# A change to a kernel

A Trainium2 kernel in raw Bass. Each change is traced through the code before it is run; then its result is given, and at the end why.

## The inputs

From the reference program:

~~~python
kernel_name = 'mk_adj_preln_d2_adj_r2_81eb5b'
_drawn_inputs = setup_inputs
def setup_inputs(seed: int=0):
    np.random.seed(seed)
    _w = jnp.asarray
    def _rec_inputs():
        import jax
        import jax.numpy as jnp
        _gk = jax.random.key(seed)
        x = -0.0005207 + 1.001 * jax.random.normal(jax.random.fold_in(_gk, 1), (8192, 128), jnp.float32)
        _w = (1.0 + jnp.arange(8192, dtype=jnp.float32)) ** (-0.5)
        _w = _w / _w.mean()
        _pij = jnp.clip(0.000488281 * _w[:, None] * _w[None, :], 0.0, 1.0)
        _a = jax.random.uniform(jax.random.fold_in(_gk, 2), (8192, 8192)) < _pij
        adj = _a.astype(jnp.int32)
        return (x, adj)
    x, adj = _rec_inputs()
    def _L0_gnn_setup():
        import jax, jax.numpy as jnp
        import numpy as np
        N = 4096
        D_IN = 128
        D_OUT = 128
        NEG_INF = -9000000000000000.0
        key = jax.random.key(seed)
        k1, k2, k3, k4 = jax.random.split(key, 4)
        node_features = jax.random.normal(k1, (N, D_IN), dtype=jnp.float32)
        adjacency_matrix = jax.random.randint(k2, (N, N), 0, 2, dtype=jnp.int32)
        W = jax.random.normal(k3, (D_OUT, D_IN), dtype=jnp.float32) / np.sqrt(D_IN)
        b_W = jnp.zeros((D_OUT,), dtype=jnp.float32)
        a_vec = jax.random.normal(k4, (2 * D_OUT,), dtype=jnp.float32) / np.sqrt(2 * D_OUT)
        b_a = jnp.zeros((1,), dtype=jnp.float32)
        return {'node_features': node_features, 'adjacency_matrix': adjacency_matrix, 'W': W, 'b_W': b_W, 'a_vec': a_vec, 'b_a': b_a}
    _L0_gnn_all = _L0_gnn_setup()
    _L0_gnn_in = {k: v for k, v in _L0_gnn_all.items() if k in ('W', 'b_W', 'a_vec', 'b_a')}
    del _L0_gnn_all
    def _L1_gnn_setup():
        import jax, jax.numpy as jnp
        import numpy as np
        N, F_IN, F_OUT = (4096, 128, 128)
        ALPHA = 0.2
        NEG = -9000000000000000.0
        key = jax.random.key(seed)
        k1, k2, k3, k4, k5 = jax.random.split(key, 5)
        h = jax.random.normal(k1, (N, F_IN), dtype=jnp.float32)
        adj = jax.random.randint(k2, (N, N), 0, 2, dtype=jnp.int32)
        W_w = jax.random.normal(k3, (F_IN, F_OUT), dtype=jnp.float32) / np.sqrt(F_IN)
        W_b = jax.random.normal(k4, (F_OUT,), dtype=jnp.float32) * 0.01
        a = jax.random.normal(k5, (2 * F_OUT, 1), dtype=jnp.float32) / np.sqrt(2 * F_OUT)
        return {'h': h, 'adj': adj, 'W_w': W_w, 'W_b': W_b, 'a': a}
    _L1_gnn_all = _L1_gnn_setup()
    _L1_gnn_in = {k: v for k, v in _L1_gnn_all.items() if k in ('W_w', 'W_b', 'a')}
    del _L1_gnn_all
    return {'x': x, 'adj': adj, 'L0_gnn_W': _L0_gnn_in['W'], 'L0_gnn_b_W': _L0_gnn_in['b_W'], 'L0_gnn_a_vec': _L0_gnn_in['a_vec'], 'L0_gnn_b_a': _L0_gnn_in['b_a'], 'L1_gnn_W_w': _L1_gnn_in['W_w'], 'L1_gnn_W_b': _L1_gnn_in['W_b'], 'L1_gnn_a': _L1_gnn_in['a']}
def setup_inputs(seed=0):
    import zlib
    import numpy as np
    out = dict(_drawn_inputs(seed))
    spreads = {'L0_gnn_b_W': (0.0, 0.1)}
    factors = {'L1_gnn_W_b': 6.954}
    for name, (base, spread) in spreads.items():
        noise = np.random.default_rng([zlib.crc32(name.encode()), seed]).standard_normal(out[name].shape)
        drawn = base * np.exp(spread * noise) if base else spread * noise
        out[name] = jnp.asarray(drawn.astype(out[name].dtype))
    for name, factor in factors.items():
        out[name] = (out[name] * factor).astype(out[name].dtype)
    return out
~~~

## The kernel

This version passes the check below. Parts that the changes do not touch are left out, as marked.

~~~python
import concourse.bass as bass
from concourse import mybir
from contextlib import ExitStack
import math
NODES = 8192
DIM = 128
LAYERS = 2
EPS = 1e-5
TILE = 128
TILES = NODES // TILE
QUADS = 4
QROWS = 32
SPAN = NODES // QUADS
RGROUPS = TILE // QROWS
BYTES = 4
BLOCKS = SPAN // (QROWS * BYTES)
CHUNKS = BLOCKS * BYTES
ONE = DIM
NEG_S, POS_T, LOG_B, LOG_D = DIM + 1, DIM + 2, DIM + 3, DIM + 4
EXT = DIM + 5
PART = DIM + 1
ROW = 2 * PART
KAPPA = 4.0
LEAK = 0.2
NO_EDGE = 9e15
MAX_T, MAX_S, MAX_W, MAX_B, MIN_W = 4.0, 32.0, 1.0, 128.0, 2.0 ** -6
LIMITS = [MAX_W, MAX_B, MAX_S, MAX_T]
EDGE_WORD = 0x20202020
LOW_Z_WORD = [0x10101010, 0x02020202]
SHIFT_G1 = [0, 3]
SHIFT_G2 = [1, 4]
KEEP_WORD = [0x30303030, 0x06060606]
VGROUPS = 4
PER_GROUP = BLOCKS // VGROUPS
X_GROUP = 16
X_HEAD = 8
HEAD = 4
TAIL = 62
NODE_STEP = 4
class Tile:
    def __init__(self, k, u=None, step=2):
        self.k, self.u, self.step = k, u, step
        self.p, self.p4 = k % 2, k % 4
        self.t = k if u is None else step * u + k
        self.n = k // 2 if u is None else step // 2 * u + k // 2
        self.n4 = k // 4 if u is None else u + k // 4
    def plus(self, d):
        return Tile(self.k + d, self.u, self.step)
    @property
    def exists(self):
        return self.u is not None or 0 <= self.k < TILES
    def wait_before(self, eng, sem, back):
        if self.u is not None or self.k - back >= 0:
            eng.wait_ge(sem, self.t - back + 1)
def sweep(eng, body, trail=0, step=2, head=HEAD):
    end = TILES - step
    for k in range(head):
        body(Tile(k))
    with eng.Fori(head // step, end // step) as u:
        for k in range(step):
            body(Tile(k, u, step))
    for k in range(end, TILES + trail):
        body(Tile(k))
def gat_kernel(nc, x, adj, w_0, b_w_0, a_vec_0, b_a_0, w_1, b_w_1, a_1, out):
    F32, F16, I8, I32, U32, FP8 = (mybir.dt.float32, mybir.dt.float16, mybir.dt.int8, mybir.dt.int32,
                                   mybir.dt.uint32, mybir.dt.float8e4)
    ALU, ACT, AX = mybir.AluOpType, mybir.ActivationFunctionType, mybir.AxisListType
    ds = bass.ds
    mask_dram = nc.dram_tensor("mask_bytes", (TILES // 2, 128, NODES), I8, kind="Internal").ap()
    rows_dram = [nc.dram_tensor(f"node_rows_{l}", (TILES, TILE, 2 * ROW), F16, kind="Internal").ap() for l in range(LAYERS)]
    st_dram = [nc.dram_tensor(f"neg_s_and_t_{l}", (2, NODES), F32, kind="Internal").ap() for l in range(LAYERS)]
    x1_dram = nc.dram_tensor("x_after_layer_0", (NODES, DIM), F32, kind="Internal").ap()
    with ExitStack() as ctx:
        def sb(name, shape, dt):
            return ctx.enter_context(nc.sbuf_tensor(name, shape, dt))
        def ps(name):
            return ctx.enter_context(nc.psum_tensor(name, [128, 512], F32))
        def sem(name):
            return ctx.enter_context(nc.semaphore(name))
        adj_sb = sb("adj_sb", [128, RGROUPS, SPAN], I32)
        sign_a = sb("sign_a", [128, 2, NODES], I8)
        sign_z = sb("sign_z", [128, 2, NODES], I8)
        pair_a = sb("pair_a", [128, NODES], I8)
        masks = sb("masks", [128, 2, 2, NODES], I8)
        g1, g2 = masks[:, 0, :, :], masks[:, 1, :, :]
        x_all = masks[:].rearrange("p m s c -> p (m s c)").bitcast(F32).rearrange("p (t d) -> p t d", d=DIM)
        picks = sign_z[:].rearrange("p s c -> p (s c)").bitcast(F32)
        pick_s = picks[:, 0:RGROUPS * 128].rearrange("p (r q) -> p r q", q=128)
        pick_t = picks[:, RGROUPS * 128:(RGROUPS + BLOCKS) * 128].rearrange("p (b q) -> p b q", q=128)
        t_row = sb("t_row", [128, SPAN], F32)
        node_rows = sb("node_rows", [128, CHUNKS, 2 * ROW], F16)
        nat = sb("nat", [128, 2 * TILES], F32)
        nat_t = sb("nat_t", [128, TILE], F32)
        neg_s = sb("neg_s", [128, TILES * RGROUPS], F32)
        coef_a = sb("coef_a", [128, TILES], F32)
        coef_c = sb("coef_c", [128, TILES], F32)
# ... lines 97 to 132 left out
        verdict = sb("verdict", [128, 2], F32)
        use_general = sb("use_general", [128, 1], I32)
        acc = [[ps(f"acc_{p}_{s}") for s in range(2)] for p in range(2)]
        ps_t = [ps(f"ps_t_{p}") for p in range(2)]
        t_banks = acc[0] + acc[1]
        ps_h = ps("ps_h")
        ps_mean = ps("ps_mean")
        weights_loaded, ident_ready, picks_ready = sem("weights_loaded"), sem("ident_ready"), sem("picks_ready")
        setup_pe, setup_dve = sem("setup_pe"), sem("setup_dve")
        x_head, x_rest, rows_free = sem("x_head"), sem("x_rest"), sem("rows_free")
        adj_loaded = [sem(f"adj_loaded_{r}") for r in range(RGROUPS)]
        cast_done = sem("cast_done")
        packed, pair_stored, pair_loaded = sem("packed"), sem("pair_stored"), sem("pair_loaded")
        class LayerSems:
            def __init__(self, l):
                self.zsign_act, self.zsign_dve = sem(f"zsign_act_{l}"), sem(f"zsign_dve_{l}")
                self.edge_bits, self.turned = sem(f"edge_bits_{l}"), sem(f"turned_{l}")
                self.g1_ready, self.g_ready = sem(f"g1_ready_{l}"), sem(f"g_ready_{l}")
                self.tile_summed = sem(f"tile_summed_{l}")
                self.part_a, self.part_ac, self.fin = sem(f"part_a_{l}"), sem(f"part_ac_{l}"), sem(f"fin_{l}")
                self.x_old = [sem(f"x_old_{l}_{p}") for p in range(2)]
                self.x_stored = [sem(f"x_stored_{l}_{p}") for p in range(2)]
                self.stats, self.mean_var = sem(f"stats_{l}"), sem(f"mean_var_{l}")
                self.centred, self.var_eps, self.rstd = sem(f"centred_{l}"), sem(f"var_eps_{l}"), sem(f"rstd_{l}")
                self.turned_ps, self.centred_t = sem(f"turned_ps_{l}"), sem(f"centred_t_{l}")
                self.h_raw, self.ext = sem(f"h_raw_{l}"), sem(f"ext_{l}")
                self.h_sum, self.h_mean, self.st_kept = sem(f"h_sum_{l}"), sem(f"h_mean_{l}"), sem(f"st_kept_{l}")
                self.b_and_d, self.high_b, self.high_d, self.low = \
                    sem(f"b_and_d_{l}"), sem(f"high_b_{l}"), sem(f"high_d_{l}"), sem(f"low_{l}")
                self.rows_stored = [sem(f"rows_stored_{l}_{p}") for p in range(4 - 2 * l)]
                self.nat_ps, self.nat_sb = sem(f"nat_ps_{l}"), sem(f"nat_sb_{l}")
                self.s_picked, self.t_picked = sem(f"s_picked_{l}"), sem(f"t_picked_{l}")
                self.t_row_dve, self.t_row_act = sem(f"t_row_dve_{l}"), sem(f"t_row_act_{l}")
                self.neg_s, self.mean_kept, self.coefs = sem(f"neg_s_{l}"), sem(f"mean_kept_{l}"), sem(f"coefs_{l}")
                self.rows_loaded = [sem(f"rows_loaded_{l}_{g}") for g in range(VGROUPS)]
        S = [LayerSems(l) for l in range(LAYERS)]
# ... lines 169 to 172 left out
        def row_slot(l, T):
            return (T.p4, T.n4) if l == 0 else (T.p, T.n)
        FIN = 6
        def x_of(l, T):
            return x_all[:, ds(T.t, 1), :].rearrange("p o d -> p (o d)") if l == 0 else x_new[:, T.p, :]
        fast_path = ctx.enter_context(ExitStack())
        block = fast_path.enter_context(nc.Block())
        @block.sync
        def _(sp):
            def load_adj(T, r):
                for a in range(QUADS):
                    sp.nop(nofuse=True)
                    sp.dma_start(adj_sb[QROWS * a:QROWS * (a + 1), r, :],
                                 adj[ds(T.t * TILE + QROWS * r, QROWS), SPAN * a:SPAN * (a + 1)]) \
                      .then_inc(adj_loaded[r], 16)
            def load_x_old(l, T):
                if T.u is not None or T.k >= 2:
                    sp.wait_ge(S[l].fin, FIN * (T.t - 1))
                sp.nop(nofuse=True)
                sp.dma_start(x_old[:, T.p, :], x_src[l][ds(T.t * TILE, TILE), :]).then_inc(S[l].x_old[T.p], 16)
            def store_x_new(l, T):
                sp.wait_ge(S[l].fin, FIN * (T.t + 1))
                sp.nop(nofuse=True)
                sp.dma_start(x_dst[l][ds(T.t * TILE, TILE), :], x_new[:, T.p, :]).then_inc(S[l].x_stored[T.p], 16)
            def store_rows(l, T):
                sp.wait_ge(S[l].low, T.t + 1)
                sp.nop(nofuse=True)
                slot, _ = row_slot(l, T)
                sp.dma_start(rows_dram[l][ds(T.t, 1), :, :].rearrange("o p r -> p (o r)"), row_parts[:, slot, :]) \
                  .then_inc(S[l].rows_stored[slot], 16)
            def load_rows(l, a, g):
                src = rows_dram[l][BLOCKS * a + PER_GROUP * g:BLOCKS * a + PER_GROUP * (g + 1), :, :]
                dst = node_rows[QROWS * a:QROWS * (a + 1), BYTES * PER_GROUP * g:BYTES * PER_GROUP * (g + 1), :]
                sp.dma_start(dst.rearrange("p (b k) r -> p b (k r)", k=BYTES),
                             src.rearrange("b (j k) r -> j b (k r)", k=BYTES)).then_inc(S[l].rows_loaded[g], 16)
            sp.dma_start(w_raw[0][:], w_0).then_inc(weights_loaded, 16)
            sp.dma_start(w_raw[1][:], w_1).then_inc(weights_loaded, 16)
            x_tiles = x.rearrange("(t m) d -> m t d", m=TILE)
            first = X_GROUP
            sp.dma_start(x_all[:, 0:first, :], x_tiles[:, 0:first, :]).then_inc(x_head, 16)
# ... lines 213 to 217 left out
                sp.dma_start(b_a_sb[:], b_a_0.partition_broadcast(128)).then_inc(weights_loaded, 16)
            def load_x_group(g):
                sp.dma_start(x_all[:, first * g:first * (g + 1), :], x_tiles[:, first * g:first * (g + 1), :]).then_inc(x_rest, 16)
            load_x_group(1)
            def load_quadrant(a):
                for p in range(4):
                    sp.wait_ge(S[0].rows_stored[p], 16 * BLOCKS // 4 * (a + 1))
                for g in range(VGROUPS):
                    load_rows(0, a, g)
            adj_after = [BLOCKS, 2 * BLOCKS, 2 * BLOCKS + 3, 3 * BLOCKS]
            for a in range(QUADS):
                for k in range(BLOCKS * a, BLOCKS * a + NODE_STEP):
                    store_rows(0, Tile(k))
                    if k in (0, 2):
                        load_x_group(2 + k // 2)
                    if k in adj_after:
                        load_adj(Tile(0), adj_after.index(k))
                if a:
                    load_quadrant(a - 1)
                with sp.Fori(BLOCKS // NODE_STEP * a + 1, BLOCKS // NODE_STEP * (a + 1)) as u:
                    for k in range(NODE_STEP):
                        store_rows(0, Tile(k, u, NODE_STEP))
            load_quadrant(QUADS - 1)
            load_x_old(0, Tile(0))
            load_x_old(0, Tile(1))
            def load_pair(T):
                T.wait_before(sp, S[1].edge_bits, 1)
                sp.nop(nofuse=True)
                sp.dma_start(pair_a[:], mask_dram[ds(T.n, 1), :, :].rearrange("o p c -> p (o c)")).then_inc(pair_loaded, 16)
            def layer_0_tile(T):
                if T.plus(1).exists:
                    for r in range(RGROUPS):
                        sp.wait_ge(cast_done, RGROUPS * T.t + r + 1)
                        load_adj(T.plus(1), r)
                if T.plus(-3).exists:
                    store_x_new(0, T.plus(-3))
                    load_x_old(0, T.plus(-1))
                if T.plus(-4).exists:
                    store_rows(1, T.plus(-4))
            sweep(sp, layer_0_tile)
            load_x_old(0, Tile(TILES - 1))
            def reload_rows(g):
                for a in range(QUADS):
                    if (a, g) != (QUADS - 1, VGROUPS - 1):
                        load_rows(1, a, g)
            store_rows(1, Tile(TILES - 4))
# ... lines 264 to 287 left out
            def layer_1_tile(T):
                if T.p == 1 and T.plus(1).exists:
                    load_pair(T.plus(1))
                if T.plus(-2).exists:
                    store_x_new(1, T.plus(-2))
                    load_x_old(1, T)
            for k in range(HEAD):
                layer_1_tile(Tile(k))
            with sp.Fori(HEAD // 2, TAIL // 2) as u:
                for k in range(2):
                    layer_1_tile(Tile(k, u))
# ... lines 299 to 305 left out
        def _(pool):
            pool.memset(minus_half[:], -0.5).then_inc(ident_ready, 1)
            pool.memset(averager[:], 1.0 / NODES).then_inc(ident_ready, 1)
            pool.memset(ident[:], 0.0).then_inc(ident_ready, 1)
            pool.wait_ge(ident_ready, 3)
            pool.affine_select(out=ident[:], in_=ident[:], compare_op=ALU.not_equal, fill=1.0, base=0,
                               pattern=[[-1, 128]], channel_multiplier=1).then_inc(ident_ready, 1)
            pool.wait_ge(ident_ready, 4)
            t_columns = ident[:, TILES:2 * TILES].rearrange("p (a b) -> p b a", a=QUADS)
            def build_picks():
                for r in range(RGROUPS):
                    pool.tensor_copy(pick_s[:, r, :].rearrange("p (a i) -> p a i", a=QUADS),
                                     ident[:, QROWS * r:QROWS * (r + 1)].unsqueeze(1).to_broadcast([128, QUADS, QROWS])) \
                        .then_inc(picks_ready, 1)
                for b in range(BLOCKS):
                    pool.tensor_copy(pick_t[:, b, :].rearrange("p (a i) -> p a i", a=QUADS),
                                     t_columns[:, b, :].unsqueeze(2).to_broadcast([128, QUADS, QROWS])).then_inc(picks_ready, 1)
            build_picks()
            nat_v = nat[:].rearrange("p (c t) -> p c t", c=2)
            def node_step(l, T):
                pool.wait_ge(S[l].var_eps, T.t + 1)
                T.wait_before(pool, S[l].ext, 2)
                pool.nop(nofuse=True)
                pool.tensor_tensor(rstd[:, T.p, :], var_eps[:, T.p, :], minus_half[:], ALU.pow).then_inc(S[l].rstd, 1)
            def node_rest(l, T):
                pool.wait_ge(S[l].ext, T.t + 1)
                if T.u is None and T.k == 0:
                    if l:
                        pool.wait_ge(S[0].h_mean, 1)
                    pool.tensor_copy(h_sum[:], ext[:, T.p, 0:DIM]).then_inc(S[l].h_sum, 1)
                else:
                    pool.wait_ge(S[l].h_sum, T.t)
                    pool.nop(nofuse=True)
                    pool.tensor_tensor(h_sum[:], h_sum[:], ext[:, T.p, 0:DIM], ALU.add).then_inc(S[l].h_sum, 1)
                pool.tensor_copy(nat_v[:, :, ds(T.t, 1)], ext[:, T.p, NEG_S:POS_T + 1].rearrange("p (c o) -> p c o", o=1)) \
                    .then_inc(S[l].st_kept, 1)
                if l == 0:
                    return
                pool.wait_ge(S[l].b_and_d, T.t + 1)
                slot, used = row_slot(l, T)
                if T.u is not None or used:
                    pool.wait_ge(S[l].rows_stored[slot], 16 * used)
                pool.nop(nofuse=True)
                pool.tensor_scalar(row_parts[:, slot, ROW:ROW + PART], ext[:, T.p, 0:PART], b_and_d[:, T.p, 1:2], 1.0,
                                   ALU.mult, ALU.mult).then_inc(S[l].high_d, 1)
            for l in range(LAYERS):
                if l:
                    pool.wait_ge(S[0].nat_ps, 1)
                    pool.wait_ge(S[0].coefs, 2)
                    pool.wait_ge(limits, n_limits)
                def body(T):
                    if l and T.u is None and T.k == TILES - 2:
                        pool.wait_ge(S[0].turned, TILES)
                        build_picks()
                    if T.exists:
                        node_step(l, T)
                    rest = T.plus(l - 1)
                    if rest.exists:
                        node_rest(l, rest)
                sweep(pool, body, trail=1 - l, step=[NODE_STEP, 2][l])
        @block.tensor
        def _(pe):
            pe.wait_ge(weights_loaded, 7 * 16)
            pe.wait_ge(ident_ready, 4)
            for l in range(LAYERS):
                pe.transpose(ps_t[l][:, 0:128], w_raw[l][:], ident[:]).then_inc(setup_pe, 1)
            pe.wait_ge(setup_dve, LAYERS)
            w_oi = [w_raw[0], w_tr[1]]
            for l in range(LAYERS):
# ... lines 375 to 378 left out
            def turn(l, T):
                pe.wait_ge(S[l].centred, T.t + 1)
                T.wait_before(pe, S[l].centred_t, 2)
                pe.transpose(ps_t[T.p][:, 0:DIM], centred[:, T.p, :], ident[:]).then_inc(S[l].turned_ps, 1)
            def project(l, T):
                pe.wait_ge(S[l].centred_t, T.t + 1)
                T.wait_before(pe, S[l].ext, 1)
                pe.matmul(ps_h[:, 0:EXT], centred_t[:, T.p, :], w_ext[l][:], start=True, stop=True).then_inc(S[l].h_raw, 1)
            def close_nodes(l):
                pe.wait_ge(S[l].st_kept, TILES)
                pe.wait_ge(S[l].centred_t, TILES)
                pe.transpose(ps_t[0][:, 0:128], nat[:], ident[:]).then_inc(S[l].nat_ps, 1)
                pe.wait_ge(picks_ready, (l + 1) * (RGROUPS + BLOCKS))
                for r in range(RGROUPS):
                    pe.matmul(ps_t[1][:, TILES * r:TILES * (r + 1)], pick_s[:, r, :], nat[:, 0:TILES], start=True, stop=True) \
                      .then_inc(S[l].s_picked, 1)
# ... lines 395 to 403 left out
            def first_nodes(T):
                if T.u is None and T.k == 0:
                    turn(0, T)
                    turn(0, T.plus(1))
                project(0, T)
                if T.plus(2).exists:
                    turn(0, T.plus(2))
# ... lines 411 to 413 left out
            for l in range(LAYERS):
                def tile(T):
# ... lines 416 to 421 left out
                    for c in range(CHUNKS):
                        if T.u is None and T.k == 0 and c % (CHUNKS // VGROUPS) == 0:
                            pe.wait_ge(S[l].rows_loaded[c // (CHUNKS // VGROUPS)], 16 * QUADS)
                        for s in range(2):
                            mm = pe.matmul(acc[T.p][s][:, 0:ROW], stationary[s][:, c // BYTES, c % BYTES, :],
# ... lines 427 to 455 left out
        def _(act):
            def node_copy(l, T):
                act.wait_ge(S[l].turned_ps, T.t + 1)
                T.wait_before(act, S[l].h_raw, 2)
                nc.scalar.copy(centred_t[:, T.p, :], ps_t[T.p][:, 0:DIM]).then_inc(S[l].centred_t, 1)
            def node_high(l, T):
# ... lines 462 to 465 left out
                slot, used = row_slot(l, T)
                if T.u is not None or used:
                    act.wait_ge(S[l].rows_stored[slot], 16 * used)
                nc.scalar.activation(b_and_d[:, T.p, :], ext[:, T.p, LOG_B:LOG_D + 1], ACT.Exp).then_inc(S[l].b_and_d, 1)
                act.wait_ge(S[l].b_and_d, T.t + 1)
                nc.scalar.activation(row_parts[:, slot, 0:PART], ext[:, T.p, 0:PART], ACT.Copy, scale=b_and_d[:, T.p, 0:1]) \
                  .then_inc(S[l].high_b, 1)
                if l == 0:
                    nc.scalar.activation(row_parts[:, slot, ROW:ROW + PART], ext[:, T.p, 0:PART], ACT.Copy,
                                         scale=b_and_d[:, T.p, 1:2]).then_inc(S[l].high_d, 1)
            def cast(T, r):
                if r == 0 and (T.u is not None or T.k >= 2):
                    act.wait_ge(S[0].edge_bits, T.t - 1)
                    act.wait_ge(packed, T.t - 1)
                act.wait_ge(adj_loaded[r], 16 * QUADS * (T.t + 1))
                nc.scalar.activation(sign_a[:, T.p, SPAN * r:SPAN * (r + 1)], adj_sb[:, r, :], ACT.Sign, scale=-1.0) \
                  .then_inc(cast_done, 1)
            def store_pair(T):
                act.wait_ge(packed, T.t + 1)
                act.nop(nofuse=True)
                act.dma_start(mask_dram[ds(T.n, 1), :, :].rearrange("o p c -> p (o c)"), pair_a[:]).then_inc(pair_stored, 16)
            def z_sign(l, T, r):
                if r == 0:
                    T.wait_before(act, S[l].turned, 2)
                nc.scalar.activation(sign_z[:, T.p, SPAN * r:SPAN * (r + 1)], t_row[:], ACT.Sign, scale=-1.0,
                                     bias=neg_s[:, ds(RGROUPS * T.t + r, 1)]).then_inc(S[l].zsign_act, 1)
            def part_one(l, T):
                act.wait_ge(S[l].tile_summed, T.t + 1)
                T.wait_before(act, S[l].part_ac, 2)
                nc.scalar.activation(part_a[:, T.p, :], acc[T.p][0][:, 0:ROW], ACT.Copy, scale=coef_a[:, ds(T.t, 1)]) \
                  .then_inc(S[l].part_a, 1)
            def keep_t(l):
# ... lines 498 to 505 left out
            def open_layer(l):
                act.wait_ge(S[l].st_kept, TILES)
                if l:
                    act.wait_ge(S[l - 1].part_ac, TILES)
                    act.wait_ge(S[l - 1].part_a, TILES)
                nc.scalar.activation(coef_a[:], nat[:, 0:TILES], ACT.Exp, scale=-1.0).then_inc(S[l].coefs, 1)
                nc.scalar.activation(coef_c[:], nat[:, 0:TILES], ACT.Exp, scale=-LEAK).then_inc(S[l].coefs, 1)
            def first_nodes(T):
                if T.u is None and T.k == 0:
                    node_copy(0, T)
                if T.plus(1).exists:
                    node_copy(0, T.plus(1))
                node_high(0, T)
                if T.u is None and T.k >= TILES - RGROUPS:
                    cast(Tile(0), T.k - (TILES - RGROUPS))
# ... lines 521 to 531 left out
            def layer_0_tile(T):
                before, done, ahead = T.plus(-2), T.plus(-1), T.plus(2)
                if done.exists:
                    part_one(0, done)
                if T.p == 1 and T.exists and (T.u is not None or T.k < TILES):
                    store_pair(T)
                if ahead.exists:
                    cast(ahead, 0)
                if before.exists:
                    node_copy(1, before)
                if ahead.exists:
                    z_sign(0, ahead, 0)
                    cast(ahead, 1)
                    z_sign(0, ahead, 1)
                    cast(ahead, 2)
                if before.exists:
                    node_high(1, before)
                if ahead.exists:
                    cast(ahead, 3)
# ... lines 551 to 559 left out
            def layer_1_tile(T):
                if T.plus(-1).exists:
                    part_one(1, T.plus(-1))
                if T.plus(2).exists:
                    for r in range(2):
                        z_sign(1, T.plus(2), r)
            sweep(act, layer_1_tile, trail=1)
        @block.vector
        def _(dve):
            def node_stats(l, T):
                if l:
                    dve.wait_ge(S[0].fin, FIN * (T.t + 1))
                T.wait_before(dve, S[l].mean_var, 2)
                nc.vector.bn_stats(stats[:, T.p, :], x_of(l, T)).then_inc(S[l].stats, 1)
            def node_mean(l, T):
                dve.wait_ge(S[l].stats, T.t + 1)
                T.wait_before(dve, S[l].centred, 2)
                T.wait_before(dve, S[l].var_eps, 2)
                dve.nop(nofuse=True)
                nc.vector.bn_aggr(mean_var[:, T.p, :], stats[:, T.p, :]).then_inc(S[l].mean_var, 1)
            def node_centre(l, T):
                dve.wait_ge(S[l].mean_var, T.t + 1)
                T.wait_before(dve, S[l].turned_ps, 2)
                nc.vector.tensor_scalar(centred[:, T.p, :], x_of(l, T), mean_var[:, T.p, 0:1], 0.0, ALU.subtract, ALU.max) \
                    .then_inc(S[l].centred, 1)
                T.wait_before(dve, S[l].rstd, 2)
                nc.vector.tensor_scalar(var_eps[:, T.p, :], mean_var[:, T.p, 1:2], EPS, None, ALU.add) \
                    .then_inc(S[l].var_eps, 1)
# ... lines 588 to 598 left out
            def step(ins):
                n_steps[0] += 1
                ins.then_inc(steps, 1)
            def settle():
                dve.wait_ge(steps, n_steps[0])
# ... lines 604 to 631 left out
            def node_ext(l, T):
# ... lines 633 to 639 left out
                nc.vector.scalar_tensor_tensor(out=ext[:, T.p, :], in0=ps_h[:, 0:EXT], scalar=rstd[:, T.p, 0:1],
                                               in1=bias[l][:], op0=ALU.mult, op1=ALU.add).then_inc(S[l].ext, 1)
            def node_low(l, T, s):
                dve.wait_ge([S[l].high_b, S[l].high_d][s], T.t + 1)
# ... lines 644 to 650 left out
            def z_sign(l, T, r):
                if T.u is None and T.k < 2 and l:
                    dve.wait_ge(S[l - 1].turned, TILES)
                T.wait_before(dve, S[l].turned, 2)
                nc.vector.tensor_scalar(sign_z[:, T.p, SPAN * r:SPAN * (r + 1)], t_row[:],
                                        neg_s[:, ds(RGROUPS * T.t + r, 1)], -1.0, ALU.is_gt, ALU.mult) \
                  .then_inc(S[l].zsign_dve, 1)
            def mask_bits(l, T):
                if l == 0:
                    dve.wait_ge(cast_done, RGROUPS * (T.t + 1))
                    edges = sign_a[:, T.p, :].bitcast(U32)
                else:
# ... lines 663 to 679 left out
            def turn_bits(l, T):
                dve.wait_ge(S[l].edge_bits, T.t + 1)
                if T.u is None and T.k < 2 and l:
                    dve.wait_ge(S[l - 1].tile_summed, TILES)
                T.wait_before(dve, S[l].tile_summed, 2)
                nc.vector.transpose(g2[:, T.p, :].bitcast(U32).rearrange("p (b r i) -> p r b i", r=RGROUPS, i=QROWS),
                                    sign_z[:, T.p, :].bitcast(U32).rearrange("p (r b i) -> p r b i", r=RGROUPS, i=QROWS)) \
                  .then_inc(S[l].turned, 1)
            def split_g1(l, T):
                dve.wait_ge(S[l].turned, T.t + 1)
                words = g2[:, T.p, :].bitcast(U32)
                nc.vector.tensor_scalar(g1[:, T.p, :].bitcast(U32), words, SHIFT_G1[T.p], EDGE_WORD,
                                        ALU.logical_shift_left, ALU.bitwise_and).then_inc(S[l].g1_ready, 1)
            def split_g2(l, T):
                words = g2[:, T.p, :].bitcast(U32)
                dve.wait_ge(S[l].g1_ready, T.t + 1)
                nc.vector.tensor_scalar(words, words, SHIFT_G2[T.p], EDGE_WORD,
                                        ALU.logical_shift_left, ALU.bitwise_and).then_inc(S[l].g_ready, 1)
            def finish_weigh(l, T):
                dve.wait_ge(S[l].part_a, T.t + 1)
                dve.wait_ge(S[l].tile_summed, T.t + 1)
                nc.vector.scalar_tensor_tensor(out=part_ac[:, T.p, :], in0=acc[T.p][1][:, 0:ROW], scalar=coef_c[:, ds(T.t, 1)],
                                               in1=part_a[:, T.p, :], op0=ALU.mult, op1=ALU.add).then_inc(S[l].part_ac, 1)
            def finish_join(l, T):
                dve.wait_ge(S[l].part_ac, T.t + 1)
                nc.vector.tensor_tensor(joined[:, T.p, :], part_ac[:, T.p, 0:PART], part_ac[:, T.p, PART:ROW], ALU.add) \
                    .then_inc(S[l].fin, 1)
            def finish_empty(l, T):
                dve.wait_ge(S[l].fin, FIN * T.t + 1)
                nc.vector.tensor_scalar(empty[:, T.p, :], joined[:, T.p, DIM:PART], 0.0, None, ALU.is_equal) \
                    .then_inc(S[l].fin, 1)
            def finish_mean(l, T):
                dve.wait_ge(S[l].fin, FIN * T.t + 2)
                nc.vector.tensor_tensor(den[:, T.p, :], joined[:, T.p, DIM:PART], empty[:, T.p, :], ALU.add) \
                    .then_inc(S[l].fin, 1)
                nc.vector.scalar_tensor_tensor(out=numer[:, T.p, :], in0=h_mean[:], scalar=empty[:, T.p, :],
                                               in1=joined[:, T.p, 0:DIM], op0=ALU.mult, op1=ALU.add).then_inc(S[l].fin, 1)
            def finish_divide(l, T):
                dve.wait_ge(S[l].fin, FIN * T.t + 3)
                nc.vector.reciprocal(rden[:, T.p, :], den[:, T.p, :]).then_inc(S[l].fin, 1)
            def finish_add(l, T):
# ... lines 721 to 728 left out
                nc.vector.scalar_tensor_tensor(out=x_new[:, T.p, :], in0=numer[:, T.p, :], scalar=rden[:, T.p, :],
                                               in1=x_old[:, T.p, :], op0=ALU.mult, op1=ALU.add).then_inc(S[l].fin, 1)
            n_limit_steps = [0]
            def limit_step(ins):
                n_limit_steps[0] += 1
                ins.then_inc(limits, 1)
                dve.wait_ge(limits, n_limit_steps[0])
            def keep_largest(l, k, values):
                limit_step(nc.vector.tensor_reduce(largest[:, n_limits * l + k:n_limits * l + k + 1], values, AX.X, ALU.max,
                                                   apply_absolute_value=True))
            def measure_layer(l):
                keep_largest(l, 0, w_ext[l][:, 0:DIM])
                keep_largest(l, 1, bias[l][:, 0:DIM])
                keep_largest(l, 2, nat[:, 0:TILES])
                keep_largest(l, 3, nat[:, TILES:2 * TILES])
            def mark_broken():
                for l in range(LAYERS):
                    for k in range(n_limits):
                        limit_step(nc.vector.memset(limit_row[:, n_limits * l + k:n_limits * l + k + 1], LIMITS[k]))
                    limit_step(nc.vector.tensor_scalar(broken[:, LAYERS * n_limits + l:LAYERS * n_limits + l + 1],
                                                       largest[:, n_limits * l:n_limits * l + 1], MIN_W, None, ALU.is_lt))
                nc.vector.tensor_tensor(broken[:, 0:LAYERS * n_limits], largest[:], limit_row[:], ALU.is_gt) \
                    .then_inc(broken_known, 1)
            def choose_path():
                dve.wait_ge(broken_counted, 1)
                counts = ps_mean[:, DIM:DIM + LAYERS * (n_limits + 1)]
                limit_step(nc.vector.tensor_reduce(verdict[:, 0:1], counts[:, 0:LAYERS * n_limits], AX.X, ALU.max))
                limit_step(nc.vector.tensor_reduce(verdict[:, 1:2], counts[:, LAYERS * n_limits:], AX.X, ALU.max))
                limit_step(nc.vector.tensor_scalar(verdict[:, 0:1], verdict[:, 0:1], 0.0, None, ALU.is_gt))
                limit_step(nc.vector.tensor_scalar(verdict[:, 1:2], verdict[:, 1:2], 128.0 / NODES, None, ALU.is_ge))
                nc.vector.tensor_tensor(use_general[:], verdict[:, 0:1], verdict[:, 1:2], ALU.max).then_inc(path_known, 1)
            def open_layer(l):
                dve.wait_ge(S[l].nat_ps, 1)
                if l:
                    dve.wait_ge(S[l - 1].t_picked, BLOCKS)
                    dve.wait_ge(S[l - 1].zsign_act, 2 * TILES)
                    dve.wait_ge(S[l - 1].zsign_dve, 2 * TILES)
                nc.vector.tensor_copy(nat_t[:], ps_t[0][:, 0:128]).then_inc(S[l].nat_sb, 1)
                dve.wait_ge(S[l].s_picked, RGROUPS)
                nc.vector.tensor_copy(neg_s[:].rearrange("p (t r) -> p r t", r=RGROUPS),
                                      ps_t[1][:, 0:RGROUPS * TILES].rearrange("p (r t) -> p r t", r=RGROUPS)) \
# ... lines 770 to 861 left out
            def __init__(self, l):
                self.x_loaded, self.x_normal, self.scaled = sem(f"gx_loaded_{l}"), sem(f"gx_normal_{l}"), sem(f"gx_scaled_{l}")
                self.node_steps, self.turned, self.copied = sem(f"gnode_steps_{l}"), sem(f"gturned_{l}"), sem(f"gcopied_{l}")
                self.projected, self.node_done = sem(f"gprojected_{l}"), sem(f"gnode_done_{l}")
                self.nat_turned, self.nat_copied = sem(f"gnat_turned_{l}"), sem(f"gnat_copied_{l}")
                self.st_stored, self.t_loaded = sem(f"gst_stored_{l}"), sem(f"gt_loaded_{l}")
                self.rows_loaded, self.row_steps = sem(f"grows_loaded_{l}"), sem(f"grow_steps_{l}")
                self.shifted, self.exp_done = sem(f"gshifted_{l}"), sem(f"gexp_done_{l}")
                self.p_turned, self.p_copied, self.p_used = sem(f"gp_turned_{l}"), sem(f"gp_copied_{l}"), sem(f"gp_used_{l}")
                self.x_done, self.x_stored = sem(f"gx_done_{l}"), sem(f"gx_stored_{l}")
        G = [GeneralSems(l) for l in range(LAYERS)]
        general_block = ctx.enter_context(nc.Block())
        def in_order(eng, counter, base, steps):
            done = [0]
            def step(ins):
                done[0] += 1
                assert done[0] <= steps
                ins.then_inc(counter, 1)
                eng.wait_ge(counter, base + done[0])
                eng.nop(nofuse=True)
            return step
        @general_block.sync
        def _(sp):
            with sp.If(sp.value_load(use_general[0:1, 0:1]) > 0):
                for l in range(LAYERS):
                    g = G[l]
                    with sp.Fori(0, TILES) as t:
                        sp.dma_start(x_old[:, 0, :], x_src[l][ds(t * TILE, TILE), :]).then_inc(g.x_loaded, 16)
                        sp.wait_ge(g.node_done, t + 1)
                        sp.nop(nofuse=True)
                    sp.wait_ge(g.nat_copied, 1)
                    sp.dma_start(st_dram[l].rearrange("c (t m) -> (c t) m", m=TILE), nat_t[:]).then_inc(g.st_stored, 16)
                    sp.wait_ge(g.st_stored, 16)
                    sp.dma_start(t_wide, st_dram[l][1, :].partition_broadcast(128)).then_inc(g.t_loaded, 16)
                    with sp.Fori(0, TILES) as t:
                        sp.dma_start(adj_rows, adj[ds(t * TILE, TILE), :]).then_inc(g.rows_loaded, 16)
                        sp.dma_start(x_old[:, 0, :], x_src[l][ds(t * TILE, TILE), :]).then_inc(g.rows_loaded, 16)
                        sp.wait_ge(g.x_done, t + 1)
                        sp.nop(nofuse=True)
                        sp.dma_start(x_dst[l][ds(t * TILE, TILE), :], x_new[:, 0, :]).then_inc(g.x_stored, 16)
                        sp.wait_ge(g.x_stored, 16 * t + 16)
                        sp.nop(nofuse=True)
        @general_block.gpsimd
        def _(pool):
            with pool.If(pool.value_load(use_general[0:1, 0:1]) > 0):
                for l in range(LAYERS):
                    with pool.Fori(0, TILES) as t:
                        pool.wait_ge(G[l].x_normal, t + 1)
                        pool.nop(nofuse=True)
                        pool.tensor_tensor(rstd[:, 0, :], var_eps[:, 0, :], minus_half[:], ALU.pow).then_inc(G[l].scaled, 1)
        @general_block.tensor
        def _(pe):
            with pe.If(pe.value_load(use_general[0:1, 0:1]) > 0):
                for l in range(LAYERS):
                    g = G[l]
                    with pe.Fori(0, TILES) as t:
                        pe.wait_ge(g.x_normal, t + 1)
                        pe.nop(nofuse=True)
                        pe.transpose(ps_t[0][:, 0:DIM], centred[:, 0, :], ident[:]).then_inc(g.turned, 1)
                        pe.wait_ge(g.copied, t + 1)
                        pe.nop(nofuse=True)
                        pe.matmul(ps_h[:, 0:EXT], centred_t[:, 0, :], w_ext[l][:], start=True, stop=True) \
                          .then_inc(g.projected, 1)
                        pe.wait_ge(g.node_done, t + 1)
                        pe.nop(nofuse=True)
                    pe.transpose(ps_t[0][:, 0:128], nat[:], ident[:]).then_inc(g.nat_turned, 1)
                    pe.wait_ge(g.nat_copied, 1)
                    with pe.Fori(0, TILES) as t:
                        pe.wait_ge(g.exp_done, t + 1)
                        pe.nop(nofuse=True)
                        for c in range(TILES):
                            pe.transpose(ps_t[0][:, 0:TILE], score[:, c * TILE:(c + 1) * TILE], ident[:]).then_inc(g.p_turned, 1)
                            pe.wait_ge(g.p_copied, TILES * t + c + 1)
                            pe.nop(nofuse=True)
                            pe.matmul(acc[0][0][:, 0:DIM], centred_t[:, 0, :], h_all[:, c, :],
                                      start=(c == 0), stop=(c == TILES - 1), skip_group_check=True).then_inc(g.p_used, 1)
                            pe.wait_ge(g.p_used, TILES * t + c + 1)
                            pe.nop(nofuse=True)
                        pe.wait_ge(g.x_done, t + 1)
                        pe.nop(nofuse=True)
        @general_block.scalar
        def _(act):
            with act.If(act.value_load(use_general[0:1, 0:1]) > 0):
                for l in range(LAYERS):
                    g = G[l]
                    with act.Fori(0, TILES) as t:
                        act.wait_ge(g.turned, t + 1)
                        act.nop(nofuse=True)
                        nc.scalar.copy(centred_t[:, 0, :], ps_t[0][:, 0:DIM]).then_inc(g.copied, 1)
                        act.wait_ge(g.node_done, t + 1)
                        act.nop(nofuse=True)
                    with act.Fori(0, TILES) as t:
                        act.wait_ge(g.shifted, t + 1)
                        act.nop(nofuse=True)
                        nc.scalar.activation(score, score, ACT.Exp).then_inc(g.exp_done, 1)
                        with act.Fori(0, TILES) as c:
                            act.wait_ge(g.p_turned, TILES * t + c + 1)
                            act.nop(nofuse=True)
                            nc.scalar.copy(centred_t[:, 0, :], ps_t[0][:, 0:TILE]).then_inc(g.p_copied, 1)
                            act.wait_ge(g.p_used, TILES * t + c + 1)
                            act.nop(nofuse=True)
        @general_block.vector
        def _(dve):
            node_steps, row_steps = 5, 7
            with dve.If(dve.value_load(use_general[0:1, 0:1]) > 0):
                for l in range(LAYERS):
                    g = G[l]
                    with dve.Fori(0, TILES) as t:
                        step = in_order(dve, g.node_steps, node_steps * t, node_steps)
                        dve.wait_ge(g.x_loaded, 16 * t + 16)
                        dve.nop(nofuse=True)
                        step(nc.vector.bn_stats(stats[:, 0, :], x_old[:, 0, :]))
                        step(nc.vector.bn_aggr(mean_var[:, 0, :], stats[:, 0, :]))
                        step(nc.vector.tensor_scalar(centred[:, 0, :], x_old[:, 0, :], mean_var[:, 0, 0:1], 0.0,
                                                     ALU.subtract, ALU.max))
                        nc.vector.tensor_scalar(var_eps[:, 0, :], mean_var[:, 0, 1:2], EPS, None, ALU.add).then_inc(g.x_normal, 1)
                        dve.wait_ge(g.scaled, t + 1)
                        dve.wait_ge(g.projected, t + 1)
                        dve.nop(nofuse=True)
                        step(nc.vector.scalar_tensor_tensor(out=ext[:, 0, :], in0=ps_h[:, 0:EXT], scalar=rstd[:, 0, :],
                                                            in1=bias[l][:], op0=ALU.mult, op1=ALU.add))
                        step(nc.vector.tensor_copy(nat[:].rearrange("p (c t) -> p c t", c=2)[:, :, ds(t, 1)],
                                                   ext[:, 0, NEG_S:POS_T + 1].rearrange("p (c o) -> p c o", o=1)))
                        nc.vector.tensor_copy(h_all[:, ds(t, 1), :].rearrange("p o d -> p (o d)"), ext[:, 0, 0:DIM]) \
                            .then_inc(g.node_done, 1)
                        dve.wait_ge(g.node_done, t + 1)
                        dve.nop(nofuse=True)
                    dve.wait_ge(g.nat_turned, 1)
                    nc.vector.tensor_copy(nat_t[:], ps_t[0][:, 0:128]).then_inc(g.nat_copied, 1)
                    dve.wait_ge(g.t_loaded, 16)
                    with dve.Fori(0, TILES) as t:
                        step = in_order(dve, g.row_steps, row_steps * t, row_steps)
                        dve.wait_ge(g.rows_loaded, 32 * t + 32)
                        dve.nop(nofuse=True)
                        step(nc.vector.tensor_scalar(score, t_wide, scalar_of[:, ds(t, 1)], None, ALU.subtract))
                        step(nc.vector.scalar_tensor_tensor(out=score, in0=score, scalar=LEAK, in1=score,
                                                            op0=ALU.mult, op1=ALU.max))
                        step(nc.vector.tensor_scalar(limit, adj_rows, 0.0, 2 * NO_EDGE, ALU.is_gt, ALU.mult))
                        step(nc.vector.scalar_tensor_tensor(out=score, in0=limit, scalar=-NO_EDGE, in1=score,
                                                            op0=ALU.add, op1=ALU.min))
                        step(nc.vector.tensor_reduce(row_max, score, AX.X, ALU.max))
                        nc.vector.tensor_scalar(score, score, row_max, None, ALU.subtract).then_inc(g.shifted, 1)
                        dve.wait_ge(g.exp_done, t + 1)
                        dve.nop(nofuse=True)
                        step(nc.vector.tensor_reduce(row_sum, score, AX.X, ALU.add))
                        step(nc.vector.reciprocal(row_scale, row_sum))
                        dve.wait_ge(g.p_used, TILES * t + TILES)
                        dve.nop(nofuse=True)
                        nc.vector.scalar_tensor_tensor(out=x_new[:, 0, :], in0=acc[0][0][:, 0:DIM], scalar=row_scale,
                                                       in1=x_old[:, 0, :], op0=ALU.mult, op1=ALU.add).then_inc(g.x_done, 1)
                        dve.wait_ge(g.x_done, t + 1)
                        dve.nop(nofuse=True)
_INS = ['x', 'adj', 'L0_gnn_W', 'L0_gnn_b_W', 'L0_gnn_a_vec', 'L0_gnn_b_a', 'L1_gnn_W_w', 'L1_gnn_W_b', 'L1_gnn_a']
def kernel(**inputs):
# ... lines 1016 to 1021 left out
    for name in _INS:
        a = _np.ascontiguousarray(inputs[name])
        arrays[f"in_{name}_dram"] = a
        args.append(nc.dram_tensor(f"in_{name}_dram", a.shape, _mybir.dt.from_np(a.dtype), kind="ExternalInput").ap())
    args.append(nc.dram_tensor("out_0_dram", (NODES, DIM), _mybir.dt.float32, kind="ExternalOutput").ap())
# ... lines 1027 to 1030 left out
~~~

## The check

Each version is built for the chip and then run in the instruction-level simulator with its race detector on. The run must end, and the outputs must be finite and agree with the reference within bounds. A version can fail by a data race, a semaphore race, a deadlock, NaN or inf, wrong values, a read of memory that it has not written, or a refusal by the build. The simulator fills memory that was never written with NaN and refuses most reads of bytes that still belong to an earlier tile. The race detector takes semaphore waits and drains, with what follows from them, as order. Queue order serves between TensorE's matmuls and transposes, except in the row-tile case below; on another engine it does not order a compute instruction's write after an earlier compute instruction's read, whatever the distance. It also counts as data races, when nothing orders them, two engines on one PSUM bank and 32-partition quadrant, reads included; two matmuls from different row tiles of one tiling mode into one bank and quadrant; and two Pool instructions in which different Q7 cores both read or both write the same 16 partitions, the cores being counted from each operand's start partition. A wait on an engine's compute instruction covers its earlier compute instructions. Most reads of SBUF or PSUM bytes last written under another tensor's name are refused, padding included.

## Change 1, to the kernel above

~~~diff
--- before.py
+++ after.py
@@ -37,6 +37,7 @@
 HEAD = 4
 TAIL = 62
 NODE_STEP = 4
+LOADS_AHEAD = 4
 class Tile:
     def __init__(self, k, u=None, step=2):
         self.k, self.u, self.step = k, u, step
@@ -52,8 +53,8 @@
     def wait_before(self, eng, sem, back):
         if self.u is not None or self.k - back >= 0:
             eng.wait_ge(sem, self.t - back + 1)
-def sweep(eng, body, trail=0, step=2, head=HEAD):
-    end = TILES - step
+def sweep(eng, body, trail=0, step=2, head=HEAD, tail=None):
+    end = TILES - (tail or step)
     for k in range(head):
         body(Tile(k))
     with eng.Fori(head // step, end // step) as u:
@@ -78,6 +79,7 @@
         def sem(name):
             return ctx.enter_context(nc.semaphore(name))
         adj_sb = sb("adj_sb", [128, RGROUPS, SPAN], I32)
+        adj_index = sb("adj_index", [128, 2, RGROUPS], I32)
         sign_a = sb("sign_a", [128, 2, NODES], I8)
         sign_z = sb("sign_z", [128, 2, NODES], I8)
         pair_a = sb("pair_a", [128, NODES], I8)
@@ -141,7 +143,7 @@
         setup_pe, setup_dve = sem("setup_pe"), sem("setup_dve")
         x_head, x_rest, rows_free = sem("x_head"), sem("x_rest"), sem("rows_free")
         adj_loaded = [sem(f"adj_loaded_{r}") for r in range(RGROUPS)]
-        cast_done = sem("cast_done")
+        cast_done, index_ready = sem("cast_done"), sem("index_ready")
         packed, pair_stored, pair_loaded = sem("packed"), sem("pair_stored"), sem("pair_loaded")
         class LayerSems:
             def __init__(self, l):
@@ -179,12 +181,6 @@
         block = fast_path.enter_context(nc.Block())
         @block.sync
         def _(sp):
-            def load_adj(T, r):
-                for a in range(QUADS):
-                    sp.nop(nofuse=True)
-                    sp.dma_start(adj_sb[QROWS * a:QROWS * (a + 1), r, :],
-                                 adj[ds(T.t * TILE + QROWS * r, QROWS), SPAN * a:SPAN * (a + 1)]) \
-                      .then_inc(adj_loaded[r], 16)
             def load_x_old(l, T):
                 if T.u is not None or T.k >= 2:
                     sp.wait_ge(S[l].fin, FIN * (T.t - 1))
@@ -224,14 +220,11 @@
                     sp.wait_ge(S[0].rows_stored[p], 16 * BLOCKS // 4 * (a + 1))
                 for g in range(VGROUPS):
                     load_rows(0, a, g)
-            adj_after = [BLOCKS, 2 * BLOCKS, 2 * BLOCKS + 3, 3 * BLOCKS]
             for a in range(QUADS):
                 for k in range(BLOCKS * a, BLOCKS * a + NODE_STEP):
                     store_rows(0, Tile(k))
                     if k in (0, 2):
                         load_x_group(2 + k // 2)
-                    if k in adj_after:
-                        load_adj(Tile(0), adj_after.index(k))
                 if a:
                     load_quadrant(a - 1)
                 with sp.Fori(BLOCKS // NODE_STEP * a + 1, BLOCKS // NODE_STEP * (a + 1)) as u:
@@ -245,10 +238,6 @@
                 sp.nop(nofuse=True)
                 sp.dma_start(pair_a[:], mask_dram[ds(T.n, 1), :, :].rearrange("o p c -> p (o c)")).then_inc(pair_loaded, 16)
             def layer_0_tile(T):
-                if T.plus(1).exists:
-                    for r in range(RGROUPS):
-                        sp.wait_ge(cast_done, RGROUPS * T.t + r + 1)
-                        load_adj(T.plus(1), r)
                 if T.plus(-3).exists:
                     store_x_new(0, T.plus(-3))
                     load_x_old(0, T.plus(-1))
@@ -321,6 +310,27 @@
                     pool.tensor_copy(pick_t[:, b, :].rearrange("p (a i) -> p a i", a=QUADS),
                                      t_columns[:, b, :].unsqueeze(2).to_broadcast([128, QUADS, QROWS])).then_inc(picks_ready, 1)
             build_picks()
+            pool.iota(adj_index[:].rearrange("p b r -> p (b r)"), pattern=[[QUADS * TILE, 2], [QUADS * QROWS, RGROUPS]], base=0,
+                      channel_multiplier=QUADS).then_inc(index_ready, 1)
+            pool.wait_ge(index_ready, 1)
+            for a in range(1, QUADS):
+                part = adj_index[QROWS * a:QROWS * (a + 1), :, :].rearrange("p b r -> p (b r)")
+                pool.tensor_scalar(part, part, float(a - QUADS * QROWS * a), 1.0, ALU.add, ALU.mult).then_inc(index_ready, 1)
+            adj_rows_of_2048 = adj.rearrange("n (a c) -> (n a) c", a=QUADS)
+            def load_adj(T):
+                pool.wait_ge(index_ready, QUADS + T.t)
+                for r in range(RGROUPS):
+                    if T.u is not None or T.k:
+                        pool.wait_ge(cast_done, RGROUPS * (T.t - 1) + r + 1)
+                    pool.nop(nofuse=True)
+                    pool.indirect_dma_start(out=adj_sb[:, r, :], out_offset=None, in_=adj_rows_of_2048,
+                                            in_offset=bass.IndirectOffsetOnAxis(ap=adj_index[:, T.p, r:r + 1], axis=0)) \
+                        .then_inc(adj_loaded[r], 16)
+                if T.u is None and T.k == 0:
+                    pool.engine_nop().then_inc(index_ready, 1)
+                else:
+                    pool.tensor_scalar(adj_index[:, 1 - T.p, :], adj_index[:, 1 - T.p, :], float(2 * QUADS * TILE), 1.0,
+                                       ALU.add, ALU.mult).then_inc(index_ready, 1)
             nat_v = nat[:].rearrange("p (c t) -> p c t", c=2)
             def node_step(l, T):
                 pool.wait_ge(S[l].var_eps, T.t + 1)
@@ -350,19 +360,26 @@
                                    ALU.mult, ALU.mult).then_inc(S[l].high_d, 1)
             for l in range(LAYERS):
                 if l:
+                    load_adj(Tile(1))
                     pool.wait_ge(S[0].nat_ps, 1)
                     pool.wait_ge(S[0].coefs, 2)
                     pool.wait_ge(limits, n_limits)
+                    for k in range(2, LOADS_AHEAD):
+                        load_adj(Tile(k))
                 def body(T):
                     if l and T.u is None and T.k == TILES - 2:
                         pool.wait_ge(S[0].turned, TILES)
                         build_picks()
+                    if l == 0 and T.u is None and T.k == HEAD - 1:
+                        load_adj(Tile(0))
+                    if l and T.plus(LOADS_AHEAD).exists:
+                        load_adj(T.plus(LOADS_AHEAD))
                     if T.exists:
                         node_step(l, T)
                     rest = T.plus(l - 1)
                     if rest.exists:
                         node_rest(l, rest)
-                sweep(pool, body, trail=1 - l, step=[NODE_STEP, 2][l])
+                sweep(pool, body, trail=1 - l, step=[NODE_STEP, 2][l], tail=[NODE_STEP, LOADS_AHEAD][l])
         @block.tensor
         def _(pe):
             pe.wait_ge(weights_loaded, 7 * 16)
@@ -477,7 +494,7 @@
                 if r == 0 and (T.u is not None or T.k >= 2):
                     act.wait_ge(S[0].edge_bits, T.t - 1)
                     act.wait_ge(packed, T.t - 1)
-                act.wait_ge(adj_loaded[r], 16 * QUADS * (T.t + 1))
+                act.wait_ge(adj_loaded[r], 16 * (T.t + 1))
                 nc.scalar.activation(sign_a[:, T.p, SPAN * r:SPAN * (r + 1)], adj_sb[:, r, :], ACT.Sign, scale=-1.0) \
                   .then_inc(cast_done, 1)
             def store_pair(T):
~~~

### Trace

1. Hunks in order.
- `LOADS_AHEAD = 4`: new constant.
- `sweep` gains `tail`; `end = TILES - (tail or step)`.
- New SBUF tensor `adj_index` [128, 2, 4] int32, 32 bytes a partition.
- New semaphore `index_ready`.
- SP `load_adj` removed, with `adj_after`, its prologue calls and the `cast_done` waits in SP `layer_0_tile`.
- Pool: `iota` into `adj_index`, three in-place `tensor_scalar` fixes on partitions 32a..32a+31, view `adj_rows_of_2048`, new `load_adj` (four indirect DMAs into `adj_sb[:, r, :]`, `adj_loaded[r]` += 16, then an index update, `index_ready` += 1).
- Pool layer loop: `load_adj` calls for tile 0 (l=0), tiles 1..3 (before the l=1 sweep), tile t+4 (inside it); `tail`.
- ACT `cast`: waits `adj_loaded[r] >= 16 * (T.t + 1)`.

2. Index values. Do they address the rows the old loads did? Old: partition p = 32a+i, group r, tile t held `adj[128t + 32r + i, 2048a:2048(a+1)]`. In the view that is row 4(128t+32r+i)+a = 512t+128r+4i+a. The iota gives 512b+128r+4p = 512b+128r+128a+4i. The fix adds `a - QUADS * QROWS * a` = a−128a, leaving 512b+128r+4i+a. For b=0,1 this is tiles 0 and 1. The largest index, t=63, r=3, i=31, a=3: 32256+384+124+3 = 32767, the last of 32768 rows, and exact in fp32. Each row is 2048 int32, the shape of `adj_sb[:, r, :]`. The setup is right.

3. Updates. `load_adj(0)` only does `engine_nop`. `load_adj(1)` adds 1024 to slot 0, making tile 2. `load_adj(2)` adds 1024 to slot 1, making tile 3. `load_adj(63)` reads slot 1 and pushes slot 0 to tile 64, never read. Every load finds its own tile's indices if the accesses are ordered.

4. `index_ready` counts. Iota 1, fixes 2..4, `load_adj(t)` leaves 5+t. `pool.wait_ge(index_ready, QUADS + T.t)`: t=0 waits 4 (all fixes), t=1 waits 5, t=2 waits 6 (the update of slot 0 issued in `load_adj(1)`), t=63 waits 67. All increments come from Pool instructions, and the check lets a wait on a compute instruction cover the engine's earlier compute instructions. Read after write on the index closes with this line.

5. Write after read on the index. The update in `load_adj(t)` writes slot 1−p, which the DMAs of tile t−1 read as offsets. Is their completion known? Before it Pool waits `cast_done >= RGROUPS * (T.t - 1) + r + 1` for r=0..3; for t=1 that ends at 4, for t=10 at 40. Cast (t−1, r) waited `adj_loaded[r] >= 16 * t`, the full count of DMA (t−1, r). So all four readers have completed. For t=0 no update is made, and no wait is needed. The update does not touch slot p, which the DMAs just issued read: bytes 0..15 against 16..31 of each partition.

6. `adj_sb` and `adj_loaded`. DMA (t, r) overwrites `adj_sb[:, r, :]`, read by cast (t−1, r); the same `cast_done` wait orders it, with the count the removed SP line used (4(t−1)+r+1). One DMA a tile now raises `adj_loaded[r]` by 16, matching `16 * (T.t + 1)`. DMA (t+1, r) is issued only after cast (t, r), which follows the wait for 16(t+1), so one DMA is in flight per semaphore and no other increment can meet the wait. The removed SP waits guarded only these loads.

7. The three fixes run back to back, each carrying `.then_inc(index_ready, 1)` but with no wait between them:
`pool.tensor_scalar(part, part, ...)` on partitions 32..63, 64..95, 96..127.
The check counts two Pool instructions as racing when different Q7 cores both read or both write the same 16 partitions, cores counted from each operand's start partition. Fix 1: core 0 has 32..47, core 1 has 48..63. Fix 2: core 0 has 64..79, core 1 80..95. Fix 3: 96..111, 112..127. Among the three no 16 partitions are shared. The iota before them wrote partitions 32..47 with core 2, but `pool.wait_ge(index_ready, 1)` orders it.

8. The Pool neighbours of the fixes, under the same rule. Earlier: the `build_picks` copies read and write all 128 partitions, core 2 on 32..47. They precede the iota, and the wait on the iota covers them. Later: the l=0 sweep begins with `node_step(0, Tile(0))`:
`pool.wait_ge(S[l].var_eps, T.t + 1)`, then `pool.tensor_tensor(rstd[:, T.p, :], var_eps[:, T.p, :], minus_half[:], ALU.pow)`.
With 128 partitions from partition 0, core 2 reads and writes 32..47, core 4 has 64..79, core 6 has 96..111. Fix 1 reads and writes 32..47 with core 0; fixes 2 and 3 likewise use core 0 for 64..79 and 96..111. Does anything order fix 3 before this `tensor_tensor`? The `var_eps` wait comes from DVE `node_centre`, whose printed waits (`mean_var`, `turned_ps`, `rstd`, skipped for t<2) do not pass through `index_ready`. `wait_before(pool, ext, 2)` is skipped at k=0. The first wait at `index_ready >= 4` is in `load_adj(Tile(0))` at k = `HEAD - 1` = 3, after `node_step` for tiles 0..2. The Trainium skill, "GPSIMD Engine Reference", states that consecutive Pool instructions form no barrier between Q7 cores: a core starts the next instruction once its own share is done. The rule as stated speaks of partitions, not of bytes, and names reads against reads. Fix and `node_step(0, 0)` are such a pair, unordered in every run. The doubt is whether the rule applies to different tensors; the declaration of `rstd` is left out.

9. Deadlock. `load_adj(0)` waits on nothing outside Pool. `load_adj(1)` waits casts (0, r), issued in ACT `first_nodes` at k=60..63, which need only l=0 Pool work already issued. `load_adj(2)` needs casts of tile 1, whose call site is left out. In the sweep, body(T) waits casts of T+3 before `node_step(1, T)`. ACT issues those in `layer_0_tile(T+1)`, with `node_high(1, T-1)` before `cast(ahead, 3)`; that needs `rstd` of T−1, issued in the previous Pool body. ACT `layer_0_tile(T+2)` casts T+4, loaded in body(T), then `node_high(1, T)`, after `node_step(1, T)` of the same body. No printed cycle. With `tail=4`, the loop covers t=4..59 and loads 8..63; the head loads 4..7; k=60..63 load nothing, and k=62 still calls `build_picks`.

10. Legality. Indirect DMA is issued from GpSimd, as the Trainium skill, "DMA: Bandwidth & Descriptors", assigns it; all Pool operands are in SBUF, with start partitions 0, 32, 64, 96. The `ALU.pow` and index ops show no PSUM operand.

11. Weighing. Indices, semaphore counts, the index slot reuse and `adj_sb` reuse all close on printed waits. The open fault is step 8: the partition-offset fixes and the following full-width Pool instruction put different cores on the same 16 partitions with no wait between, met at the start of the kernel on every schedule. A build refusal or a cycle in omitted lines is less supported. The forecast is a data race.

Verdict before the run: it fails with a data race (chance of passing: 40 in 100).

### Result

The version failed with a data race.

~~~text
RaceCondition: Serialization hazard (Pool instruction with Q7 core 0 reading SBUF partitions 32-47 then Pool instruction with Q7 core 2 reading SBUF partitions 32-47): the earlier instruction is Pool instruction #31 and engine Pool is only synchronized with Pool instructions through #30 when the current instruction issues; two Q7 cores both reading, or both writing, the same 16 SBUF partitions at the same time can corrupt data and hang the Pool engine (seen on trn2 hardware). Make the Pool engine wait for the earlier instruction's completion before it issues the current one.
Earlier instruction:
I-613 :  PL TensorScalarPtr wait:S[index_ready]>=1 out=[dt.int32@adj_index_set+256:[[8, 32], [1, 8]]] in=[dt.int32@adj_index_set+256:[[8, 32], [1, 8]], -127, 1] op0=AluOpType.add reverse0=False op1=AluOpType.mult reverse1=False apply_transpose=False is_tensor_scalar_addr=False is_scalar_tensor_tensor=False is_tensor_tensor_scan=False negate_second_output=False  update:S[index_ready]++1
Current instruction:
I-618 :  PL TensorTensor out=[dt.float32@rstd_set:[[2, 128], [1, 1]]] in=[dt.float32@var_eps_set:[[2, 128], [1, 1]], dt.float32@minus_half_set:[[1, 128], [1, 1]]] op=AluOpType.pow  update:S[rstd_0]++1
~~~

## Trying a fix

Step 8 found this: I-613 is the `adj_index` fix for a=1, with immediate -127 and Q7 core 0 on partitions 32-47, and I-618 is the `pow` of `node_step(0, Tile(0))`, with core 2 there. Pool needs a wait for `index_ready` at 4 straight after the three fixes.

~~~diff
--- before.py
+++ after.py
@@ -317,4 +317,5 @@
                 part = adj_index[QROWS * a:QROWS * (a + 1), :, :].rearrange("p b r -> p (b r)")
                 pool.tensor_scalar(part, part, float(a - QUADS * QROWS * a), 1.0, ALU.add, ALU.mult).then_inc(index_ready, 1)
+            pool.wait_ge(index_ready, QUADS)
             adj_rows_of_2048 = adj.rearrange("n (a c) -> (n a) c", a=QUADS)
             def load_adj(T):
~~~

The iota and the fixes raise `index_ready` to exactly 4, so the wait ends without any other engine and puts all three fixes before every later Pool instruction. The later index updates and `build_picks` copies start at partition 0 like their neighbours. No count or space changes. What remains is a fault that this race hid, such as a deadlock through the casts in left-out lines or a refusal of the indirect loads; the printed order makes either less likely than a pass. Chance of passing: 77 in 100.

The patched version passed the check.

The pass confirms that one wait for `index_ready` at 4 orders all three fixes before every later Pool instruction, while leaving them free to overlap each other; the patched version was not run on a chip. It cures the fault and keeps every part of the change. It gives up the overlap of the fixes with `node_step(0, Tile(0))`. The wait could also stand just before the Pool layer loop.

## Why change 1 failed

The rule comes from the check and the message: cores are counted from each operand's start partition, and two cores must not both read, or both write, the same 16 partitions unordered, whichever tensors hold the bytes. Before the change the same `node_step` was safe, because no printed Pool operand started above partition 0.

On a chip, by the message, such an overlap can corrupt data and hang the Pool engine, as seen on trn2.

The trace in hindsight. Step 8 decided it. Its doubt is settled: the rule holds across different tensors.

Two slips. Step 8 lists "`mean_var`, `turned_ps`, `rstd`, skipped for t<2"; the `mean_var` wait is unconditional, at t+1. Step 10 says "all Pool operands are in SBUF"; the indirect DMA reads `adj` from DRAM.

Step 9 rested on left-out lines: the casts of tile 1 and the waits of `node_high`. The patched version's pass settles build legality, and deadlock and index values in the simulator only. The trace named no second fault, and the run showed none.

To carry over. When a change adds a Pool instruction whose operand starts above partition 0, count the cores from that start and look for a completion wait between it and each Pool instruction, earlier or later, in which a different core also reads, or also writes, the same 16 partitions, even in another tensor.
